# A change to a kernel

A Trainium2 kernel in raw Bass. Each change is traced through the code before it is run; then its result is given, and at the end why.

## The inputs

From the reference program:

~~~python
kernel_name = 'mk_seq_postln_d2_jaxref_r8_32e182'
~~~

The reference program's inputs, by name, type and shape:

~~~text
L0_attn_x: float32 [4, 1024, 128]
L0_attn_qkv_w: float32 [128, 384]
L0_attn_qkv_b: float32 [384]
L0_attn_out_w: float32 [128, 128]
L0_attn_out_b: float32 [128]
L0_attn_g_attn: float32 [128]
L0_attn_b_attn: float32 [128]
L0_attn_g1: float32 [128]
L0_attn_b1: float32 [128]
L0_attn_g2: float32 [128]
L0_attn_b2: float32 [128]
L0_attn_w_ctx: float32 [128, 128]
L0_attn_w_x: float32 [128, 128]
L0_attn_b_inl: float32 [128]
L0_attn_ff_w1: float32 [128, 512]
L0_attn_ff_b1: float32 [512]
L0_attn_ff_w2: float32 [512, 128]
L0_attn_ff_b2: float32 [128]
L0_ffn_weight: float32 [128, 128]
L0_ffn_disha: float32 [64, 128]
L1_attn_Wqkv: float32 [128, 384]
L1_attn_bqkv: float32 [384]
L1_attn_Wout: float32 [128, 128]
L1_attn_bout: float32 [128]
L1_ffn_W1: float32 [128, 512]
L1_ffn_b1: float32 [512]
L1_ffn_W2: float32 [512, 128]
L1_ffn_b2: float32 [128]
~~~

## The kernel

This version passes the check below. Parts that the changes do not touch are left out, as marked.

~~~python
import concourse.bass as bass
from concourse import mybir
from contextlib import ExitStack
F32 = mybir.dt.float32
BF16 = mybir.dt.bfloat16
ALU = mybir.AluOpType
ACT = mybir.ActivationFunctionType
AX_X = mybir.AxisListType.X
P = 128
B, SEQ, D = 4, 1024, 128
H, HD = 16, 8
FF = 512
ITERS = 8
DT = 0.1
EPS = 1e-5
TOK = B * SEQ
TILES = TOK // P
BANK = 512
CH = 512
CT = CH // P
NCH = 4
NLOOP = TOK // (CH * NCH)
# ... lines 23 to 25 left out
PARTS = 3
MROW = NPROD * HD
ROWS = 64
GH = 4
PAIRS = GH // 2
NG = H // GH
QT = SEQ // P
QH = SEQ // CH
NGRP = B * NG
NPER = NGRP * QH
# ... lines 36 to 41 stand in the diff
        if out and part == order[j - 1] + 1:
            out[-1][2] += 1
        else:
            out.append([j, part, 1])
    return out
LOADS = 2 * 16 * (len(part_runs(QPART)) + len(part_runs(KPART)))
W_AT = {}
_at = 0
for _n, _w in (("q0", D), ("k0", D), ("v0", D), ("o0", D), ("ctx", D), ("x", D), ("f1", FF), ("f2", FF),
# ... lines 51 to 58 left out
def chunk_tiles(it, c):
    return bass.ds((it * NCH + c) * CT, CT)
# ... lines 61 to 66 left out
        for n, at in enumerate(range(0, keys, BANK)):
# ... lines 68 to 75 left out
def stage_semaphores(nc, ctx, prefix, taken):
    def sem(n):
        taken.append(ctx.enter_context(nc.semaphore(f"{prefix}_{n}")))
        return taken[-1]
    return sem
def retire(nc, taken):
    with nc.Block() as block:
        @block.sync
        def _(sp):
            for s in taken:
                sp.sem_clear(s)
def load_group(sp, scr, slots, loaded, g):
    b, u = divmod(g, NG)
    for side, order in enumerate((QPART, KPART)):
        for j, part, n in part_runs(order):
            heads = scr[side][part * HD:(part + n) * HD, u * GH:(u + 1) * GH, b * SEQ:(b + 1) * SEQ]\
                .rearrange("d (h two) t -> two d h t", two=2)
            for par in range(2):
                sp.dma_start(slots[side][u][ROWS * par + j * HD:ROWS * par + (j + n) * HD, :, :], heads[par])\
                    .then_inc(loaded[u], 16)
def attention_order(NU, m_ends, k_ends, step_last):
# ... lines 97 to 100 left out
    at = {}
# ... lines 102 to 107 left out
    for m, last in enumerate(step_last):
        first = last if m == 0 or step_last[m - 1] == last - 1 else last - 1
        if first == last:
            put(last + 2, ("weigh", m, 0, 1))
        else:
            put(last + 2, ("weigh", m, 0, 2))
            put(last + 3, ("weigh", m, 1, 2))
    for q in range(NPER):
        put(m_ends[q] - ahead, ("split", q))
        put(m_ends[q] - 1 - ahead + 4, ("turn_max", q))
        put(k_ends[q] + 3, ("evacuate", q))
        put(k_ends[q] + 4, ("turn_out", q))
# ... lines 120 to 126 stand in the diff
    assert len(kunits) == NU
    u_ends = [max(k for k, x in enumerate(units) if x[0] == qh) + 1 for qh in range(QH)]
    s_ends = [max(k for k, x in enumerate(kunits) if steps[x[0]][0] == qh) + 1 for qh in range(QH)]
    m_ends = [g * NU + e for g in range(NGRP) for e in u_ends]
    k_ends = [g * NU + e for g in range(NGRP) for e in s_ends]
    step_end = [max(k for k, x in enumerate(kunits) if x[0] == n) for n in range(NS)]
    step_last = [g * NU + e for g in range(NGRP) for e in step_end]
    first_of = [min(n for n, s in enumerate(steps) if s[0] == qh) for qh in range(QH)]
    last_of = [max(n for n, s in enumerate(steps) if s[0] == qh) for qh in range(QH)]
    diagonal = [causal and kt * P >= qh * CH for qh, kt, _ in steps]
    ND = sum(diagonal)
    PRING = 4
    RING = 3
    MCOLS = GH * CT
    order = attention_order(NU, m_ends, k_ends, step_last)
    ring = [e for e in order if e[0] in ("key", "max", "turn_max", "turn_out")]
# ... lines 143 to 146 left out
    with ExitStack() as ctx:
        def sb(n, shape, dt):
            return ctx.enter_context(nc.sbuf_tensor(f"{name}_{n}", shape, dt))
        sem = stage_semaphores(nc, ctx, name, taken)
# ... lines 151 to 155 left out
        rest = sb("rest", [P, MCOLS], F32)
        parts = [sb(f"parts{i}", [P, 3, MCOLS], BF16) for i in range(2)]
# ... lines 158 to 160 left out
        ps = ctx.enter_context(nc.psum_tensor(f"{name}_ps", [P, 8 * BANK], F32))
# ... lines 162 to 165 left out
        max_rows = [sem(f"max_rows{i}") for i in range(4)]
        (scored, reduced, keyed, exped, masked, weighed, evacuated, out_turned, recips, normed, max_split, split_part,
         max_turned, max_copied, max_stored, v_clear, v_ready, cleared, joined) = (sem(n) for n in (
# ... lines 169 to 171 left out
        @block.sync
        def _(sp):
            def put_max(q):
                g, qh = divmod(q, QH)
                sp.wait_ge(max_copied, q + 1)
                sp.dma_start(scr_m[q, :, :], msp[q % 2][:, :]).then_inc(max_stored, 16)
                sp.wait_ge(max_stored, 16 * (q + 1))
                mine = scr_m[q, :, :].rearrange("(s h two t) c -> two s h t c", s=3, two=2, t=CT)
# ... lines 180 to 187 stand in the diff
                    if g:
                        sp.wait_ge(keyed, g * NU + 1)
                    load_group(sp, scr, slots, loaded, g + 3)
                elif entry[0] == "turn_max":
                    put_max(entry[1])
        @block.gpsimd
        def _(pool):
            def values(g):
                b, u = divmod(g, NG)
                if g >= 2:
                    pool.wait_ge(weighed, NS * (g - 1))
                pool.tensor_copy(vs[g % 2][:, :, :, 0:HD],
                                 v_tm[:, b * QT:(b + 1) * QT, u * GH * HD:(u + 1) * GH * HD]
                                 .rearrange("p t (h d) -> p t h d", d=HD)).then_inc(v_ready, 1)
            def split(q):
                flat, to = negm[q % 2].rearrange("p h t -> p (h t)"), parts[q % 2]
# ... lines 204 to 387 left out
    def __init__(self, ctx, nc, taken, name, roots):
        def sb(n, shape):
            return ctx.enter_context(nc.sbuf_tensor(f"{name}_{n}", shape, F32))
        sem = stage_semaphores(nc, ctx, name, taken)
        self.eps, self.neg_half = roots
        self.bst, self.mv = sb("bst", [P, NCH, CT, 6]), sb("mv", [P, NCH, CT, 2])
        self.ve, self.rs = sb("ve", [P, NCH, CT]), sb("rs", [P, NCH, CT])
        self.stats_in, self.mean_var, self.eps_added, self.rooted, self.done = (
            sem(n) for n in ("stats_in", "mean_var", "eps_added", "rooted", "done"))
    def on_vector(self, dve, n0, before, src, dst):
        def stats(c):
            for t in range(CT):
                last = dve.bn_stats(self.bst[:, c, t, :], src(c)[:, t, :])
            last.then_inc(self.stats_in, 1)
# ... lines 402 to 405 left out
        def scale(c):
            dve.wait_ge(self.rooted, n0 + c + 1)
            for t in range(CT):
                last = dve.tensor_scalar(dst(c)[:, t, :], src(c)[:, t, :], self.mv[:, c, t, 0:1],
                                         self.rs[:, c, t:t + 1], ALU.subtract, ALU.mult)
            last.then_inc(self.done, 1)
# ... lines 412 to 424 left out
    def root(self, pool, n, c):
        pool.wait_ge(self.mean_var, n + 1)
        pool.tensor_tensor(self.ve[:, c, :], self.mv[:, c, :, 1], self.eps[:, 0:CT], ALU.add)\
            .then_inc(self.eps_added, 1)
        pool.wait_ge(self.eps_added, n + 1)
        pool.tensor_tensor(self.rs[:, c, :], self.ve[:, c, :], self.neg_half[:, 0:CT], ALU.pow)\
            .then_inc(self.rooted, 1)
def turn(pe, bank, src, ident):
    for t in range(CT):
        last = pe.transpose(bank[:, t * P:(t + 1) * P], src[:, t * P:(t + 1) * P], ident)
    return last
def tokens_out(pe, bank, src, weight):
    for t in range(CT):
        last = pe.matmul(bank[:, t * P:(t + 1) * P], src[:, t * P:(t + 1) * P], weight, start=True, stop=True)
    return last
class Qkv:
    def __init__(self, ctx, nc, taken, name, wq, wk, wv, bq, bk, bv, scr, slots, loaded, written, v_tm, x32, part):
        sem = stage_semaphores(nc, ctx, name, taken)
        self.w, self.wv = (wq, wk), wv
        self.b, self.bv, self.scr, self.v_tm, self.x32 = (bq, bk), bv, scr, v_tm, x32
        self.part, self.slots, self.loaded, self.written = part, slots, loaded, written
        self.mm = [sem("q_mm"), sem("k_mm")]
        self.ev = [sem("q_ev"), sem("k_ev")]
        self.first = [sem("q_first"), sem("k_first")]
        self.rest1 = [sem("q_rest1"), sem("k_rest1")]
        self.second = [sem("q_second"), sem("k_second")]
        self.parted = [sem("q_parted"), sem("k_parted")]
        self.v_mm, self.v_ev = sem("v_mm"), sem("v_ev")
# ... lines 453 to 484 left out
    def rest(self, eng, s, it):
        for c in range(NCH):
            eng.wait_ge(self.first[s], NCH * it + c + 1)
            eng.tensor_tensor(self.x32[s][:, c, :], self.x32[s][:, c, :], self.part[s][:, c, 0, :], ALU.subtract)\
                .then_inc(self.rest1[s], 1)
        for c in range(NCH):
            eng.wait_ge(self.second[s], NCH * it + c + 1)
            eng.tensor_tensor(self.part[s][:, c, 2, :], self.x32[s][:, c, :], self.part[s][:, c, 1, :],
                              ALU.subtract).then_inc(self.parted[s], 1)
    def values(self, dve, it, bank):
        for c in range(NCH):
            dve.wait_ge(self.v_mm, NCH * it + c + 1)
            dve.tensor_tensor(self.v_tm[:, chunk_tiles(it, c), :], bank[4 + c].rearrange("p (t f) -> p t f", f=P),
                              self.bv.unsqueeze(1).to_broadcast([P, CT, P]), ALU.add).then_inc(self.v_ev, 1)
# ... lines 499 to 515 left out
def rows(t):
    return t.rearrange("p (t f) -> p t f", f=P)
def banks(ps):
    return [ps[:, n * BANK:(n + 1) * BANK] for n in range(8)]
def first_stage(nc, taken, W, C, R, scr, slots, loaded, written, x_in, x_tm, v_tm, ident, roots):
    with ExitStack() as ctx:
        def sb(n, shape=(P, NCH, CH), dt=F32):
            return ctx.enter_context(nc.sbuf_tensor(f"a_{n}", list(shape), dt))
        sem = stage_semaphores(nc, ctx, "a", taken)
        part = [sb(f"part{i}", (P, NCH, PARTS, CH), BF16) for i in range(2)]
        n_tm, xT, q32, k32 = sb("n_tm"), sb("xT"), sb("q32"), sb("k32")
        bank = banks(ctx.enter_context(nc.psum_tensor("a_ps", [P, 8 * BANK], F32)))
        ln = Norm(ctx, nc, taken, "a_ln", roots)
        qkv = Qkv(ctx, nc, taken, "a_qkv", W("q0"), W("k0"), W("v0"), C("bq0"), C("bk0"), R("bv0"),
# ... lines 530 to 533 left out
        def _(sp):
            qkv.on_sync(sp)
        @block.gpsimd
        def _(pool):
# ... lines 538 to 543 left out
        def _(act):
# ... lines 545 to 553 left out
        def _(dve):
            dve.sem_inc(qkv.v_ev, FREE)
            dve.sem_inc(qkv.parted[0], FREE)
            with dve.Fori(0, NLOOP) as it:
                def before(c):
                    dve.wait_ge(x_in[c * CH // SEQ], 16 * (it + 1))
                ln.on_vector(dve, NCH * it, before, lambda c: x_tm[:, chunk_tiles(it, c), :],
                             lambda c: rows(n_tm[:, c, :]))
                qkv.values(dve, it, bank)
                qkv.rest(dve, 0, it)
        @block.tensor
        def _(pe):
            with pe.Fori(0, NLOOP) as it:
                for c in range(NCH):
                    pe.wait_ge(ln.done, NCH * it + c + 1)
# ... lines 569 to 796 stand in the diff
            return ctx.enter_context(nc.sbuf_tensor(f"e_{n}", list(shape), dt))
        sem = stage_semaphores(nc, ctx, "e", taken)
        xb, x1, y3, yb, hT, x4, y4 = (sb(n) for n in "xb x1 y3 yb hT x4 y4".split())
        at, aT = hh = sb("at_hh0"), sb("aT_hh1")
        bank = banks(ctx.enter_context(nc.psum_tensor("e_ps", [P, 8 * BANK], F32)))
        ln5, ln6 = (Norm(ctx, nc, taken, f"e_ln{i}", roots) for i in (5, 6))
        (at_ready, at_turned, aT_ready, o_mm, xb_ready, x1_ready, yb_ready, y3_turned, hT_ready, f_mm, relued, d_mm,
         x4_ready) = (sem(n) for n in ("at_ready at_turned aT_ready o_mm xb_ready x1_ready yb_ready y3_turned "
                                       "hT_ready f_mm relued d_mm x4_ready").split())
        stored = [sem(f"stored{c}") for c in range(NCH)]
        block = ctx.enter_context(nc.Block())
        @block.sync
        def _(sp):
            for c in range(NCH):
                sp.sem_inc(stored[c], FREE)
# ... lines 812 to 819 left out
        def _(pool):
# ... lines 821 to 859 left out
            def norm(ln, n0, before, src, dst):
                ln.on_vector(dve, n0, before, lambda c: rows(src[:, c, :]), lambda c: rows(dst[:, c, :]))
# ... lines 862 to 879 left out
        def _(pe):
            pe.sem_inc(d_mm, FREE)
            with pe.Fori(0, NLOOP) as it:
# ... lines 883 to 894 left out
                def down(c):
                    pe.wait_ge(relued, FREE + 4 * (n0 + c) + 4)
                    for i in range(CT):
                        for j in range(4):
                            last = pe.matmul(bank[c][:, i * P:(i + 1) * P], hh[c % 2][:, j, i * P:(i + 1) * P],
                                             W("g2")[:, j * P:(j + 1) * P], start=j == 0, stop=j == 3)
                    last.then_inc(d_mm, 1)
# ... lines 902 to 912 left out
def two_layer_kernel(nc, x, w_pack, c_pack, r_pack, out):
    scr = [nc.dram_tensor(f"scr_{n}", [PARTS * HD, H, TOK], BF16, kind="Internal").ap() for n in ("q0", "k0", "q1", "k1")]
    scr_m = [nc.dram_tensor(f"scr_m{i}", [NPER, 3 * GH * CT, P], BF16, kind="Internal").ap() for i in range(2)]
    with ExitStack() as ctx:
        def sb(n, shape, dt=F32):
            return ctx.enter_context(nc.sbuf_tensor(n, shape, dt))
        def sem(n):
            return ctx.enter_context(nc.semaphore(n))
        def words(t):
            return t.rearrange("p h t -> p (h t)").bitcast(F32)
        x_tm = sb("x_tm", [P, TILES, D])
        v_tm = sb("v_tm", [P, TILES, D])
        attn_tm = sb("attn_tm", [P, TILES, D])
        w_sb = sb("w_sb", [P, W_COLS])
# ... lines 927 to 939 stand in the diff
        def C(n):
# ... lines 941 to 948 stand in the diff
        W_FIRST = 3 * D
        with nc.Block() as block:
            @block.sync
            def _(sp):
                for b in range(B):
                    if b >= len(x_in):
                        sp.wait_ge(x_in[b % len(x_in)], 16 * (b // len(x_in)))
                    sp.dma_start(x_tm[:, b * QT:(b + 1) * QT, :],
                                 x[b, :, :].rearrange("(n p) d -> p n d", p=P)).then_inc(x_in[b % len(x_in)], 16)
                sp.dma_start(w_sb[:, W_FIRST:], w_pack[:, W_FIRST:]).then_inc(w_in, 16)
                sp.wait_ge(cut_out, 2)
                sp.wait_ge(id_ready, 1)
                for par in range(2):
                    for j in range(2):
                        for to, of in ((mask2, mask_neg), (id2, ident_bf)):
                            sp.dma_start(to[ROWS * par:ROWS * (par + 1), j, :], of[ROWS * j:ROWS * (j + 1), :])\
                                .then_inc(halved, 16)
                sp.wait_ge(halved, 8 * 16)
            @block.scalar
            def _(act):
# ... lines 969 to 975 left out
            def _(pool):
                pool.memset(ident[:, :], 0.0).then_inc(blank, 1)
                pool.memset(mask_neg[:, :], 0.0).then_inc(blank, 1)
                pool.memset(roots[0][:, :], EPS)
                pool.memset(roots[1][:, :], -0.5)
                pool.wait_ge(blank, 2)
                pool.affine_select(out=ident[:, :], in_=ident[:, :], compare_op=ALU.not_equal, fill=1.0, base=0,
                                   pattern=[[-1, P]], channel_multiplier=1).then_inc(cut_out, 1)
                pool.affine_select(out=mask_neg[:, :], in_=mask_neg[:, :], compare_op=ALU.is_ge, fill=-3.0e38, base=0,
                                   pattern=[[-1, P]], channel_multiplier=1).then_inc(cut_out, 1)
            @block.vector
            def _(dve):
                for u in range(NG):
                    dve.memset(words(slots[1][u][:, :, :]), BF16_ONES)
                dve.wait_ge(cut_out, 1)
# ... lines 991 to 1008 stand in the diff
    import numpy as np
    import concourse.bacc as bacc
    from concourse import mybir as mb
    from concourse.bass_utils import run_bass_kernel_spmd
    a = {n: np.asarray(v) for n, v in inputs.items()}
    def by_dim(w):
        return w.reshape(w.shape[:-1] + (H, HD)).swapaxes(-1, -2).reshape(w.shape)
    def parts0(w):
# ... lines 1017 to 1030 left out
    bq1, bk1, bv1 = parts1(a["L1_attn_bqkv"])
# ... lines 1032 to 1038 left out
    for name, v in (("x", a["L0_attn_x"]), ("w_pack", w_pack), ("c_pack", c_pack), ("r_pack", r_pack)):
        v = np.ascontiguousarray(v)
        arrays[f"in_{name}"] = v
        args.append(nc.dram_tensor(f"in_{name}", v.shape, mb.dt.from_np(v.dtype), kind="ExternalInput").ap())
    args.append(nc.dram_tensor("out_0", (B, SEQ, D), mb.dt.float32, kind="ExternalOutput").ap())
# ... lines 1044 to 1046 left out
~~~

## The check

Each version is built for the chip and then run in the instruction-level simulator with its race detector on. The run must end, and the outputs must be finite and agree with the reference within bounds. A version can fail by a data race, a semaphore race, a deadlock, NaN or inf, wrong values, a read of memory that it has not written, or a refusal by the build. The simulator fills memory that was never written with NaN and refuses most reads of bytes that still belong to an earlier tile.

## Change 1, to the kernel above

~~~diff
--- before.py
+++ after.py
@@ -36,6 +36,7 @@
 SCALE = 1.0 / float(HD) ** 0.5
 BF16_ONES = 1.0 + 0x3F80 / 2 ** 23
 FREE = 1
+LAG = 5
 def part_runs(order):
     out = []
     for j, part in enumerate(order):
@@ -120,7 +121,7 @@
     kinds = ("split", "key", "max", "weigh", "evacuate", "turn_max", "turn_out")
     out = [e for t in sorted(at) for e in sorted(at[t], key=lambda e: (kinds.index(e[0]), e[1:]))]
     return out
-def attention(nc, taken, name, causal, scr, scr_m, slots, loaded, written, v_tm, attn_tm, ident, mask2, id2, ident_bf):
+def attention(nc, taken, name, causal, scr, scr_m, slots, loaded, written, written_all, v_tm, attn_tm, ident, mask2, id2, ident_bf):
     steps, units = key_steps(causal), max_units(causal)
     kunits = key_units(steps)
     NS, NU = len(steps), len(units)
@@ -180,8 +181,8 @@
                 for par in range(2):
                     dst = Qs[g % NG][ROWS * par + MROW:ROWS * par + MROW + 3, :, qh * CH:(qh + 1) * CH]
                     sp.dma_start(dst.rearrange("p h (t c) -> p h t c", c=P), mine[par]).then_inc(max_rows[q % 4], 16)
-            for c in range(NCH):
-                sp.wait_ge(written[c], 2 * 16 * NLOOP + FREE)
+            for s in written:
+                sp.wait_ge(s, written_all)
             for entry in order:
                 if entry[0] == "key" and entry[1] % NU == 0 and entry[1] // NU + 3 < NGRP:
                     g = entry[1] // NU
@@ -569,228 +570,296 @@
                     pe.wait_ge(qkv.ev[1], FREE + NCH * it)
                     turn(pe, bank[c], n_tm[:, c, :], ident).then_inc(n_turned, 1)
                 qkv.pe(pe, it, x_ready, xT, bank)
-def middle_stage(nc, taken, W, C, R, scr, slots, loaded, written, x_tm, v_tm, attn_tm, ident, roots,
-                 wx_step, w_lin):
+def wave(steps, lag):
+    order = [(i + lag * b, b, name) for i, name in enumerate(steps) for b in range(B)]
+    return [(name, b) for _, b, name in sorted(order)]
+class RowNorm:
+    def __init__(self, ctx, nc, taken, name, roots):
+        def sb(n, shape):
+            return ctx.enter_context(nc.sbuf_tensor(f"{name}_{n}", shape, F32))
+        sem = stage_semaphores(nc, ctx, name, taken)
+        self.eps, self.neg_half = roots
+        self.bst, self.mv = sb("bst", [P, B, QT, 6]), sb("mv", [P, B, QT, 2])
+        self.ve, self.rs = sb("ve", [P, B, QT]), sb("rs", [P, B, QT])
+        self.stats_in, self.mean_var, self.eps_added, self.rooted, self.done = (
+            sem(n) for n in ("stats_in", "mean_var", "eps_added", "rooted", "done"))
+    def stats(self, dve, b, src):
+        for t in range(QT):
+            last = dve.bn_stats(self.bst[:, b, t, :], src[:, t * P:(t + 1) * P])
+        last.then_inc(self.stats_in, 1)
+        dve.wait_ge(self.stats_in, b + 1)
+        for t in range(QT):
+            last = dve.bn_aggr(self.mv[:, b, t, :], self.bst[:, b, t, :])
+        last.then_inc(self.mean_var, 1)
+    def root(self, pool, b):
+        pool.wait_ge(self.mean_var, b + 1)
+        pool.tensor_tensor(self.ve[:, b, :], self.mv[:, b, :, 1], self.eps[:, 0:QT], ALU.add).then_inc(self.eps_added, 1)
+        pool.wait_ge(self.eps_added, b + 1)
+        pool.tensor_tensor(self.rs[:, b, :], self.ve[:, b, :], self.neg_half[:, 0:QT], ALU.pow).then_inc(self.rooted, 1)
+    def scale(self, dve, b, src, dst):
+        dve.wait_ge(self.rooted, b + 1)
+        for t in range(QT):
+            last = dve.tensor_scalar(dst[:, t * P:(t + 1) * P], src[:, t * P:(t + 1) * P], self.mv[:, b, t, 0:1],
+                                     self.rs[:, b, t:t + 1], ALU.subtract, ALU.mult)
+        last.then_inc(self.done, 1)
+def turn_batch(pe, bank, src, ident):
+    for t in range(QT):
+        last = pe.transpose(bank[:, t * P:(t + 1) * P], src[:, t * P:(t + 1) * P], ident)
+    return last
+def batch_mm(pe, bank, weight, src, start=True):
+    for i in range(QH):
+        last = pe.matmul(bank[:, i * CH:(i + 1) * CH], weight, src[:, i * CH:(i + 1) * CH], start=start, stop=True,
+                         skip_group_check=not start)
+    return last
+def batch_tokens_out(pe, bank, src, weight):
+    for t in range(QT):
+        last = pe.matmul(bank[:, t * P:(t + 1) * P], src[:, t * P:(t + 1) * P], weight, start=True, stop=True)
+    return last
+BETA = (1.0 - DT) ** 0.5
+def middle_stage(nc, taken, W, C, R, scr, slots, loaded, written, x_tm, v_tm, attn_tm, ident, roots, wx_of, w_lin):
+    steps = (["turn_attn", "out", "turn_out", "scale1", "turn1", "ctx"] + [("scan", k) for k in range(ITERS)]
+             + ["turn_xs", "scale2", "turn2"] + [("up", j) for j in range(4)] + [("down", i) for i in range(4)]
+             + ["scale3", "turn3", "lin", "scale4", "turn4", "q", "k", "v"])
+    order = wave(steps, LAG)
+    up_b = 1.0 - DT * DT
     with ExitStack() as ctx:
-        def sb(n, shape=(P, NCH, CH), dt=F32):
+        def sb(n, shape, dt=F32):
             return ctx.enter_context(nc.sbuf_tensor(f"m_{n}", list(shape), dt))
         sem = stage_semaphores(nc, ctx, "m", taken)
-        pool3 = ctx.enter_context(nc.sbuf_tensor("m_n_x2_xx", [P, 3, NCH, CH], F32))
-        n_tm = pool3[:, 0, :, :]
-        x2 = y2p = pool3[:, 1, :, :]
-        xx = pool3[:, 2, :, :]
-        parts = pool3[:, :, :, :].rearrange("p a c t -> p (a c t)").bitcast(BF16)
-        parts = parts.rearrange("p (s c j t) -> p s c j t", s=2, c=NCH, j=PARTS)
-        part = [parts[:, s, :, :, :] for s in range(2)]
-        both = ctx.enter_context(nc.sbuf_tensor("m_u_t", [P, 2, NCH, CH], F32))
-        at = u = both[:, 0, :, :]
-        aT = t = both[:, 1, :, :]
-        hh = [both[:, i, :, :] for i in range(2)]
-        cT = hT = sb("cT_hT")
-        x1 = x3 = sb("x1_x3")
-        xs = y1 = sb("xs_y1")
-        w = y2 = sb("w_y2")
-        bank = banks(ctx.enter_context(nc.psum_tensor("m_ps", [P, 8 * BANK], F32)))
-        ln1, ln2, ln3, ln4 = (Norm(ctx, nc, taken, f"m_ln{i}", roots) for i in range(1, 5))
-        qkv = Qkv(ctx, nc, taken, "m_qkv", W("q1"), W("k1"), W("v1"), C("bq1"), C("bk1"), R("bv1"),
-                  scr, slots, loaded, written, v_tm, (hh[0], hh[1]), part)
-        (at_ready, at_turned, aT_ready, c_mm, cT_ready, c_turned, x1_ready, n1_turned, xs_ready, z_ready,
-         tanhed, lagged, sped, moved, xs_turned, xb_ready, x2_ready, xx_ready, n2_turned, hT_ready, f_mm, gelued,
-         o_mm, x3_ready, y1_turned, y1T_ready, lin_mm, y2p_ready, y2_turned, y2T_ready, y2_kept) = (sem(n) for n in (
-             "at_ready at_turned aT_ready c_mm cT_ready c_turned x1_ready n1_turned xs_ready z_ready tanhed lagged "
-             "sped moved xs_turned xb_ready x2_ready xx_ready n2_turned hT_ready f_mm gelued o_mm x3_ready y1_turned "
-             "y1T_ready lin_mm y2p_ready y2_turned y2T_ready y2_kept").split())
+        three = sb("three", (P, B, 3, SEQ))
+        flat = lambda t, b: t[:, b * QT:(b + 1) * QT, :].rearrange("p t f -> p (t f)")
+        aT = n_tm = u = [three[:, b, 0, :] for b in range(B)]
+        ring = [[three[:, b, 1 + i, :] for i in range(2)] for b in range(B)]
+        y1 = [three[:, b, 1, :] for b in range(B)]
+        tT = sb("cT_hT", (P, B, SEQ))
+        cT = cx = hT = yT = [tT[:, b, :] for b in range(B)]
+        attn = x1 = x3 = r1q = [flat(attn_tm, b) for b in range(B)]
+        xx = r1k = [flat(v_tm, b) for b in range(B)]
+        xs_tm = [flat(x_tm, b) for b in range(B)]
+        parts = three[:, :, :, :].rearrange("p b a t -> p b (a t)").bitcast(BF16)
+        parts = parts.rearrange("p b (s j t) -> p b s j t", s=2, j=PARTS)
+        hh = [[ring[b][0], ring[b][1], x1[b], n_tm[b]] for b in range(B)]
+        ps = ctx.enter_context(nc.psum_tensor("m_ps", [P, 8 * BANK], F32))
+        bank = [ps[:, 2 * b * BANK:2 * (b + 1) * BANK] for b in range(B)]
+        ln1, ln2, ln3, ln4 = (RowNorm(ctx, nc, taken, f"m_ln{i}", roots) for i in range(1, 5))
+        (at_turned, aT_ready, c_mm, cT_ready, c_turned, x1_ready, n1_turned, xs_ready, ctx_mm, cx_ready, xs_turned,
+         x2_ready, xb_ready, xx_ready, n2_turned, hT_ready, o_mm, x3_ready, y1_turned, y1T_ready, lin_mm, y2_turned,
+         y2T_ready, v_mm, v_ready) = (sem(n) for n in (
+             "at_turned aT_ready c_mm cT_ready c_turned x1_ready n1_turned xs_ready ctx_mm cx_ready xs_turned "
+             "x2_ready xb_ready xx_ready n2_turned hT_ready o_mm x3_ready y1_turned y1T_ready lin_mm y2_turned "
+             "y2T_ready v_mm v_ready").split())
+        f_mm, gelued = sem("f_mm"), sem("gelued")
+        assert LAG >= 4 and 2 * LAG >= ITERS
+        z_ready, tanhed, refilled, moved, lagged = (
+            [sem(f"{n}{i}") for i in range(2)] for n in "z_ready tanhed refilled moved lagged".split())
+        s_mm, s_first, s_rest, s_second, s_parted = (
+            [sem(f"{s}_{n}") for s in "qk"] for n in "mm first rest second parted".split())
         block = ctx.enter_context(nc.Block())
         @block.sync
         def _(sp):
-            qkv.on_sync(sp)
+            for name, b in order:
+                if name == "v":
+                    for s in range(2):
+                        sp.wait_ge(s_parted[s], b + 1)
+                        dst = scr[s][:, :, b * SEQ:(b + 1) * SEQ]
+                        sp.dma_start(dst.rearrange("(j d) h t -> (d h) j t", d=HD), parts[:, b, s, :, :])\
+                            .then_inc(written[b], 16)
+                    if b == 0:
+                        sp.wait_ge(written[0], 32)
+                        for g in range(NG - 1):
+                            load_group(sp, scr, slots, loaded, g)
+            for b in range(B):
+                sp.wait_ge(written[b], 32)
         @block.gpsimd
         def _(pool):
-            pool.sem_inc(qkv.parted[1], FREE)
-            with pool.Fori(0, NLOOP) as it:
-                n0 = NCH * it
-                for c in range(NCH):
-                    ln1.root(pool, n0 + c, c)
-                for c in range(NCH):
-                    for i in range(NCH):
-                        if c == 0:
-                            pool.wait_ge(written[i], FREE + 2 * 16 * it)
-                    pool.tensor_tensor(rows(xx[:, c, :]), x_tm[:, chunk_tiles(it, c), :],
-                                       R("fb2").unsqueeze(1).to_broadcast([P, CT, P]), ALU.add)\
-                        .then_inc(xb_ready, 1)
-                for k in range(ITERS):
-                    for c in range(NCH):
-                        m = (ITERS * it + k) * NCH + c
-                        pool.wait_ge(tanhed, m + 1)
-                        if k:
-                            pool.wait_ge(moved, m - NCH + 1)
-                        pool.tensor_tensor((t if k else w)[:, c, :], u[:, c, :], xs[:, c, :], ALU.subtract)\
-                            .then_inc(lagged, 1)
-                for c in range(NCH):
-                    pool.wait_ge(x2_ready, n0 + c + 1)
-                    pool.wait_ge(xb_ready, n0 + c + 1)
-                    pool.tensor_tensor(xx[:, c, :], xx[:, c, :], x2[:, c, :], ALU.add).then_inc(xx_ready, 1)
-                for c in range(NCH):
-                    ln2.root(pool, n0 + c, c)
-                for c in range(NCH):
-                    ln3.root(pool, n0 + c, c)
-                for c in range(NCH):
-                    ln4.root(pool, n0 + c, c)
-                qkv.rest(pool, 1, it)
+            for name, b in order:
+                if name == "turn_attn":
+                    pool.tensor_tensor(rows(xx[b]), rows(xs_tm[b]), R("fb2").unsqueeze(1).to_broadcast([P, QT, P]),
+                                       ALU.add).then_inc(xb_ready, 1)
+                elif name == "turn_out":
+                    ln1.root(pool, b)
+                elif name == "turn_xs":
+                    ln2.root(pool, b)
+                    pool.wait_ge(x2_ready, b + 1)
+                    pool.wait_ge(xb_ready, b + 1)
+                    pool.tensor_tensor(xx[b], xx[b], x1[b], ALU.add).then_inc(xx_ready, 1)
+                elif name == ("down", 3):
+                    ln3.root(pool, b)
+                elif name == "lin":
+                    ln4.root(pool, b)
         @block.scalar
         def _(act):
-            act.sem_inc(qkv.ev[0], FREE)
-            act.sem_inc(qkv.ev[1], FREE)
-            with act.Fori(0, NLOOP) as it:
-                n0 = NCH * it
-                for c in range(NCH):
-                    act.wait_ge(qkv.parted[0], FREE + n0)
-                    act.activation(rows(at[:, c, :]), attn_tm[:, chunk_tiles(it, c), :], ACT.Copy)\
-                        .then_inc(at_ready, 1)
-                for c in range(NCH):
-                    act.wait_ge(at_turned, n0 + c + 1)
-                    act.wait_ge(qkv.parted[1], FREE + n0)
-                    act.activation(aT[:, c, :], bank[c], ACT.Copy).then_inc(aT_ready, 1)
-                for c in range(NCH):
-                    act.wait_ge(c_mm, n0 + c + 1)
-                    act.activation(cT[:, c, :], bank[4 + c], ACT.Identity, bias=C("bo0")).then_inc(cT_ready, 1)
-                for c in range(NCH):
-                    act.wait_ge(n1_turned, n0 + c + 1)
-                    act.activation(xs[:, c, :], bank[4 + c], ACT.Identity, bias=C("b1"), scale=C("g1"))\
-                        .then_inc(xs_ready, 1)
-                for k in range(ITERS):
-                    for c in range(NCH):
-                        m = (ITERS * it + k) * NCH + c
-                        act.wait_ge(z_ready, m + 1)
-                        act.activation(u[:, c, :], bank[c], ACT.Tanh, bias=C("b_inl")).then_inc(tanhed, 1)
-                for c in range(NCH):
-                    act.wait_ge(n2_turned, n0 + c + 1)
-                    act.activation(hT[:, c, :], bank[c], ACT.Identity, bias=C("b2"), scale=C("g2"))\
-                        .then_inc(hT_ready, 1)
-                for c in range(NCH):
-                    for j in range(4):
-                        act.wait_ge(f_mm, 4 * (n0 + c) + j + 1)
-                        if c >= 2:
-                            act.wait_ge(o_mm, n0 + c - 1)
-                        act.activation(hh[c % 2][:, j, :], bank[4 + j], ACT.Gelu, bias=C(f"f{j}"))\
-                            .then_inc(gelued, 1)
-                for c in range(NCH):
-                    act.wait_ge(y1_turned, n0 + c + 1)
-                    act.activation(hT[:, c, :], bank[4 + c], ACT.Copy).then_inc(y1T_ready, 1)
-                for c in range(NCH):
-                    act.wait_ge(y2_turned, n0 + c + 1)
-                    act.activation(hT[:, c, :], bank[4 + c], ACT.Copy).then_inc(y2T_ready, 1)
-                    act.activation(x_tm[:, chunk_tiles(it, c), :], rows(y2[:, c, :]), ACT.Copy).then_inc(y2_kept, 1)
-                act.wait_ge(ln4.done, n0 + NCH)
-                qkv.act(act, it, bank)
+            for name, b in order:
+                if name == "turn_attn":
+                    act.wait_ge(at_turned, b + 1)
+                    act.activation(aT[b], bank[b], ACT.Copy).then_inc(aT_ready, 1)
+                elif name == "out":
+                    act.wait_ge(c_mm, b + 1)
+                    act.activation(cT[b], bank[b], ACT.Identity, bias=C("bo0")).then_inc(cT_ready, 1)
+                elif name == "turn1":
+                    act.wait_ge(n1_turned, b + 1)
+                    act.activation(ring[b][0], bank[b], ACT.Identity, bias=C("b1"), scale=C("g1")).then_inc(xs_ready, 1)
+                elif name == "ctx":
+                    act.wait_ge(ctx_mm, b + 1)
+                    act.activation(cx[b], bank[b], ACT.Copy).then_inc(cx_ready, 1)
+                elif name[0] == "scan":
+                    k = name[1]
+                    act.wait_ge(z_ready[b % 2], ITERS * (b // 2) + k + 1)
+                    if k:
+                        act.wait_ge(moved[b % 2], ITERS * (b // 2) + k)
+                    act.activation(u[b], bank[b], ACT.Tanh, bias=C("b_inl")).then_inc(tanhed[b % 2], 1)
+                    if k < ITERS - 1:
+                        act.wait_ge(tanhed[b % 2], ITERS * (b // 2) + k + 1)
+                        act.activation(bank[b], cx[b], ACT.Copy).then_inc(refilled[b % 2], 1)
+                elif name == "turn2":
+                    act.wait_ge(n2_turned, b + 1)
+                    act.activation(hT[b], bank[b], ACT.Identity, bias=C("b2"), scale=C("g2")).then_inc(hT_ready, 1)
+                elif name[0] == "up":
+                    j = name[1]
+                    act.wait_ge(f_mm, 4 * b + j + 1)
+                    if j == 2:
+                        act.wait_ge(xx_ready, b + 1)
+                    act.activation(hh[b][j], bank[b], ACT.Gelu, bias=C(f"f{j}")).then_inc(gelued, 1)
+                elif name == "turn3":
+                    act.wait_ge(y1_turned, b + 1)
+                    act.activation(yT[b], bank[b], ACT.Copy).then_inc(y1T_ready, 1)
+                elif name == "turn4":
+                    act.wait_ge(y2_turned, b + 1)
+                    act.activation(yT[b], bank[b], ACT.Copy).then_inc(y2T_ready, 1)
+                elif name in ("q", "k"):
+                    s = "qk".index(name)
+                    act.wait_ge(s_mm[s], b + 1)
+                    act.activation(parts[:, b, s, 0, :], bank[b], ACT.Identity, bias=C(f"b{name}1")).then_inc(s_first[s], 1)
+                    act.wait_ge(s_rest[s], b + 1)
+                    act.activation(parts[:, b, s, 1, :], (r1q, r1k)[s][b], ACT.Copy).then_inc(s_second[s], 1)
         @block.vector
         def _(dve):
-            def norm(ln, n0, before, src, dst):
-                ln.on_vector(dve, n0, before, lambda c: rows(src[:, c, :]), lambda c: rows(dst[:, c, :]))
-            dve.sem_inc(qkv.v_ev, FREE)
-            dve.sem_inc(qkv.parted[0], FREE)
-            with dve.Fori(0, NLOOP) as it:
-                n0 = NCH * it
-                def before_ln1(c):
-                    dve.wait_ge(c_turned, n0 + c + 1)
-                    dve.tensor_tensor(rows(x1[:, c, :]), rows(bank[c]), x_tm[:, chunk_tiles(it, c), :], ALU.add)\
-                        .then_inc(x1_ready, 1)
-                    dve.wait_ge(x1_ready, n0 + c + 1)
-                for c in range(NCH):
-                    dve.wait_ge(written[c], FREE + 2 * 16 * it)
-                norm(ln1, n0, before_ln1, x1, n_tm)
-                for k in range(ITERS):
-                    for c in range(NCH):
-                        m = (ITERS * it + k) * NCH + c
-                        dve.wait_ge(lagged, m + 1)
-                        if k:
-                            dve.scalar_tensor_tensor(out=w[:, c, :], in0=w[:, c, :], scalar=1.0 - DT, in1=t[:, c, :],
-                                                     op0=ALU.mult, op1=ALU.add).then_inc(sped, 1)
-                            dve.wait_ge(sped, ((ITERS - 1) * it + k - 1) * NCH + c + 1)
-                        dve.scalar_tensor_tensor(out=xs[:, c, :], in0=w[:, c, :], scalar=DT * DT, in1=xs[:, c, :],
-                                                 op0=ALU.mult, op1=ALU.add).then_inc(moved, 1)
-                def before_ln2(c):
-                    dve.wait_ge(xs_turned, n0 + c + 1)
-                    dve.tensor_tensor(x2[:, c, :], bank[4 + c], x1[:, c, :], ALU.add).then_inc(x2_ready, 1)
-                    dve.wait_ge(x2_ready, n0 + c + 1)
-                norm(ln2, n0, before_ln2, x2, n_tm)
-                def before_ln3(c):
-                    dve.wait_ge(o_mm, n0 + c + 1)
-                    dve.wait_ge(xx_ready, n0 + c + 1)
-                    dve.tensor_tensor(x3[:, c, :], bank[c], xx[:, c, :], ALU.add).then_inc(x3_ready, 1)
-                    dve.wait_ge(x3_ready, n0 + c + 1)
-                norm(ln3, n0, before_ln3, x3, y1)
-                def before_ln4(c):
-                    dve.wait_ge(lin_mm, n0 + c + 1)
-                    dve.tensor_tensor(y2p[:, c, :], bank[c], y1[:, c, :], ALU.add).then_inc(y2p_ready, 1)
-                    dve.wait_ge(y2p_ready, n0 + c + 1)
-                norm(ln4, n0, before_ln4, y2p, y2)
-                qkv.values(dve, it, bank)
-                qkv.rest(dve, 0, it)
+            for name, b in order:
+                if name == "turn_out":
+                    dve.wait_ge(c_turned, b + 1)
+                    dve.tensor_tensor(x1[b], bank[b], xs_tm[b], ALU.add).then_inc(x1_ready, 1)
+                    dve.wait_ge(x1_ready, b + 1)
+                    ln1.stats(dve, b, x1[b])
+                elif name == "scale1":
+                    ln1.scale(dve, b, x1[b], n_tm[b])
+                elif name == "ctx":
+                    dve.wait_ge(xs_ready, b + 1)
+                    dve.tensor_scalar(ring[b][1], ring[b][0], up_b / BETA, None, ALU.mult)\
+                        .then_inc(lagged[b % 2], 1)
+                elif name[0] == "scan":
+                    k = name[1]
+                    now, then = ring[b][k % 2], ring[b][(k + 1) % 2]
+                    dve.wait_ge(tanhed[b % 2], ITERS * (b // 2) + k + 1)
+                    dve.wait_ge(lagged[b % 2], ITERS * (b // 2) + k + 1)
+                    dve.scalar_tensor_tensor(out=then, in0=u[b], scalar=DT * DT / BETA ** (k + 1), in1=then,
+                                             op0=ALU.mult, op1=ALU.add).then_inc(moved[b % 2], 1)
+                    if k < ITERS - 1:
+                        dve.wait_ge(moved[b % 2], ITERS * (b // 2) + k + 1)
+                        dve.scalar_tensor_tensor(out=now, in0=then, scalar=(2.0 - DT - DT * DT) / BETA, in1=now,
+                                                 op0=ALU.mult, op1=ALU.subtract).then_inc(lagged[b % 2], 1)
+                elif name == "turn_xs":
+                    dve.wait_ge(xs_turned, b + 1)
+                    dve.scalar_tensor_tensor(out=x1[b], in0=bank[b], scalar=BETA ** ITERS, in1=x1[b],
+                                             op0=ALU.mult, op1=ALU.add).then_inc(x2_ready, 1)
+                    dve.wait_ge(x2_ready, b + 1)
+                    ln2.stats(dve, b, x1[b])
+                elif name == "scale2":
+                    ln2.scale(dve, b, x1[b], n_tm[b])
+                elif name == ("down", 3):
+                    dve.wait_ge(o_mm, b + 1)
+                    dve.wait_ge(xx_ready, b + 1)
+                    dve.tensor_tensor(x3[b], bank[b], xx[b], ALU.add).then_inc(x3_ready, 1)
+                    dve.wait_ge(x3_ready, b + 1)
+                    ln3.stats(dve, b, x3[b])
+                elif name == "scale3":
+                    ln3.scale(dve, b, x3[b], y1[b])
+                elif name == "lin":
+                    dve.wait_ge(lin_mm, b + 1)
+                    ln4.stats(dve, b, bank[b])
+                elif name == "scale4":
+                    dve.wait_ge(xb_ready, b + 1)
+                    ln4.scale(dve, b, bank[b], xs_tm[b])
+                elif name in ("q", "k"):
+                    s = "qk".index(name)
+                    rest = (r1q, r1k)[s][b]
+                    dve.wait_ge(s_first[s], b + 1)
+                    dve.scalar_tensor_tensor(out=rest, in0=bank[b], scalar=C(f"b{name}1"), in1=parts[:, b, s, 0, :],
+                                             op0=ALU.add, op1=ALU.subtract).then_inc(s_rest[s], 1)
+                    if name == "k":
+                        for s in range(2):
+                            dve.wait_ge(s_second[s], b + 1)
+                            dve.tensor_tensor(parts[:, b, s, 2, :], (r1q, r1k)[s][b], parts[:, b, s, 1, :], ALU.subtract)\
+                                .then_inc(s_parted[s], 1)
+                elif name == "v":
+                    dve.wait_ge(v_mm, b + 1)
+                    dve.wait_ge(s_parted[1], b + 1)
+                    dve.tensor_tensor(rows(r1k[b]), rows(bank[b]), R("bv1").unsqueeze(1).to_broadcast([P, QT, P]), ALU.add)\
+                        .then_inc(v_ready, 1)
         @block.tensor
         def _(pe):
-            with pe.Fori(0, NLOOP) as it:
-                n0 = NCH * it
-                for c in range(NCH):
-                    pe.wait_ge(at_ready, n0 + c + 1)
-                    pe.wait_ge(qkv.ev[1], FREE + n0)
-                    turn(pe, bank[c], at[:, c, :], ident).then_inc(at_turned, 1)
-                for c in range(NCH):
-                    pe.wait_ge(aT_ready, n0 + c + 1)
-                    pe.wait_ge(qkv.v_ev, FREE + n0)
-                    pe.matmul(bank[4 + c], W("o0"), aT[:, c, :], start=True, stop=True).then_inc(c_mm, 1)
-                for c in range(NCH):
-                    pe.wait_ge(cT_ready, n0 + c + 1)
-                    turn(pe, bank[c], cT[:, c, :], ident).then_inc(c_turned, 1)
-                for c in range(NCH):
-                    pe.wait_ge(ln1.done, n0 + c + 1)
-                    turn(pe, bank[4 + c], n_tm[:, c, :], ident).then_inc(n1_turned, 1)
-                for c in range(NCH):
-                    pe.wait_ge(xs_ready, n0 + c + 1)
-                    pe.matmul(bank[c], W("ctx"), cT[:, c, :], start=True, stop=False)
-                    pe.matmul(bank[c], W("x"), xs[:, c, :], start=False, stop=True).then_inc(z_ready, 1)
-                for k in range(ITERS - 1):
-                    for c in range(NCH):
-                        if k:
-                            pe.wait_ge(sped, ((ITERS - 1) * it + k - 1) * NCH + c + 1)
-                        else:
-                            pe.wait_ge(lagged, ITERS * n0 + c + 1)
-                        pe.matmul(bank[c], wx_step, w[:, c, :], start=False, stop=True, skip_group_check=True)\
-                            .then_inc(z_ready, 1)
-                for c in range(NCH):
-                    pe.wait_ge(moved, (ITERS * it + ITERS - 1) * NCH + c + 1)
-                    turn(pe, bank[4 + c], xs[:, c, :], ident).then_inc(xs_turned, 1)
-                for c in range(NCH):
-                    pe.wait_ge(ln2.done, n0 + c + 1)
-                    turn(pe, bank[c], n_tm[:, c, :], ident).then_inc(n2_turned, 1)
-                def down(c):
-                    pe.wait_ge(gelued, 4 * (n0 + c) + 4)
-                    for i in range(CT):
+            for name, b in order:
+                if name == "turn_attn":
+                    turn_batch(pe, bank[b], attn[b], ident).then_inc(at_turned, 1)
+                elif name == "out":
+                    pe.wait_ge(aT_ready, b + 1)
+                    batch_mm(pe, bank[b], W("o0"), aT[b]).then_inc(c_mm, 1)
+                elif name == "turn_out":
+                    pe.wait_ge(cT_ready, b + 1)
+                    turn_batch(pe, bank[b], cT[b], ident).then_inc(c_turned, 1)
+                elif name == "turn1":
+                    pe.wait_ge(ln1.done, b + 1)
+                    turn_batch(pe, bank[b], n_tm[b], ident).then_inc(n1_turned, 1)
+                elif name == "ctx":
+                    pe.wait_ge(xs_ready, b + 1)
+                    batch_mm(pe, bank[b], W("ctx"), cT[b]).then_inc(ctx_mm, 1)
+                elif name[0] == "scan":
+                    k = name[1]
+                    if k == 0:
+                        pe.wait_ge(cx_ready, b + 1)
+                    else:
+                        pe.wait_ge(refilled[b % 2], (ITERS - 1) * (b // 2) + k)
+                        pe.wait_ge(moved[b % 2], ITERS * (b // 2) + k)
+                    batch_mm(pe, bank[b], wx_of[k], ring[b][k % 2], start=False).then_inc(z_ready[b % 2], 1)
+                elif name == "turn_xs":
+                    pe.wait_ge(moved[b % 2], ITERS * (b // 2 + 1))
+                    turn_batch(pe, bank[b], ring[b][0], ident).then_inc(xs_turned, 1)
+                elif name == "turn2":
+                    pe.wait_ge(ln2.done, b + 1)
+                    turn_batch(pe, bank[b], n_tm[b], ident).then_inc(n2_turned, 1)
+                elif name[0] == "up":
+                    j = name[1]
+                    if j == 0:
+                        pe.wait_ge(hT_ready, b + 1)
+                    else:
+                        pe.wait_ge(gelued, 4 * b + j)
+                    batch_mm(pe, bank[b], W("f1")[:, j * P:(j + 1) * P], hT[b]).then_inc(f_mm, 1)
+                elif name[0] == "down":
+                    pe.wait_ge(gelued, 4 * b + 4)
+                    for t in (2 * name[1], 2 * name[1] + 1):
                         for j in range(4):
-                            last = pe.matmul(bank[c][:, i * P:(i + 1) * P], hh[c % 2][:, j, i * P:(i + 1) * P],
+                            last = pe.matmul(bank[b][:, t * P:(t + 1) * P], hh[b][j][:, t * P:(t + 1) * P],
                                              W("f2")[:, j * P:(j + 1) * P], start=j == 0, stop=j == 3)
-                    last.then_inc(o_mm, 1)
-                pe.wait_ge(x2_ready, n0 + NCH)
-                for c in range(NCH):
-                    pe.wait_ge(hT_ready, n0 + c + 1)
-                    for j in range(4):
-                        if c:
-                            pe.wait_ge(gelued, 4 * (n0 + c - 1) + j + 1)
-                        pe.matmul(bank[4 + j], W("f1")[:, j * P:(j + 1) * P], hT[:, c, :], start=True, stop=True)\
-                            .then_inc(f_mm, 1)
-                    if c:
-                        down(c - 1)
-                down(NCH - 1)
-                for c in range(NCH):
-                    pe.wait_ge(ln3.done, n0 + c + 1)
-                    turn(pe, bank[4 + c], y1[:, c, :], ident).then_inc(y1_turned, 1)
-                for c in range(NCH):
-                    pe.wait_ge(y1T_ready, n0 + c + 1)
-                    tokens_out(pe, bank[c], hT[:, c, :], w_lin).then_inc(lin_mm, 1)
-                for c in range(NCH):
-                    pe.wait_ge(ln4.done, n0 + c + 1)
-                    turn(pe, bank[4 + c], y2[:, c, :], ident).then_inc(y2_turned, 1)
-                qkv.pe(pe, it, y2T_ready, hT, bank)
+                    if name[1] == 3:
+                        last.then_inc(o_mm, 1)
+                elif name == "turn3":
+                    pe.wait_ge(ln3.done, b + 1)
+                    turn_batch(pe, bank[b], y1[b], ident).then_inc(y1_turned, 1)
+                elif name == "lin":
+                    pe.wait_ge(y1T_ready, b + 1)
+                    batch_tokens_out(pe, bank[b], yT[b], w_lin).then_inc(lin_mm, 1)
+                elif name == "turn4":
+                    pe.wait_ge(ln4.done, b + 1)
+                    turn_batch(pe, bank[b], xs_tm[b], ident).then_inc(y2_turned, 1)
+                elif name in ("q", "k"):
+                    s = "qk".index(name)
+                    if s == 0:
+                        pe.wait_ge(y2T_ready, b + 1)
+                    else:
+                        pe.wait_ge(s_rest[0], b + 1)
+                    batch_mm(pe, bank[b], W(f"{name}1"), yT[b]).then_inc(s_mm[s], 1)
+                elif name == "v":
+                    pe.wait_ge(s_rest[1], b + 1)
+                    batch_tokens_out(pe, bank[b], yT[b], W("v1")).then_inc(v_mm, 1)
 def last_stage(nc, taken, W, C, R, out, x_tm, attn_tm, ident, roots):
     with ExitStack() as ctx:
         def sb(n, shape=(P, NCH, CH), dt=F32):
@@ -927,13 +996,13 @@
         c_sb = sb("c_sb", [P, len(C_AT)])
         r_sb = sb("r_sb", [P, len(R_AT), D])
         slots = [[sb(f"{side}s{u}", [P, PAIRS, SEQ], BF16) for u in range(NG)] for side in "QK"]
-        wx_step = sb("wx_step", [P, D])
+        wx = sb("wx", [P, ITERS - 1, D])
         w_lin = sb("w_lin", [P, D])
         ident = sb("ident", [P, P])
         ident_bf = sb("ident_bf", [P, P], BF16)
         mask_neg = sb("mask_neg", [P, P], BF16)
         mask2, id2 = sb("mask2", [P, 2, P], BF16), sb("id2", [P, 2, P], BF16)
-        roots = [sb("eps", [P, CT]), sb("neg_half", [P, CT])]
+        roots = [sb("eps", [P, QT]), sb("neg_half", [P, QT])]
         def W(n):
             at, width = W_AT[n]
             return w_sb[:, at:at + width]
@@ -941,8 +1010,8 @@
             return c_sb[:, C_AT[n]:C_AT[n] + 1]
         def R(n):
             return r_sb[:, R_AT[n], :]
-        w_first_in, w_in, small_in, blank, cut_out, id_ready, halved = (sem(n) for n in (
-            "w_first_in w_in small_in blank cut_out id_ready halved").split())
+        w_first_in, w_in, small_in, blank, cut_out, id_ready, halved, lin_added = (sem(n) for n in (
+            "w_first_in w_in small_in blank cut_out id_ready halved lin_added").split())
         x_in = [sem(f"x_in{i}") for i in range(B // NLOOP)]
         loaded = [[sem(f"loaded{layer}_{u}") for u in range(NG)] for layer in range(2)]
         written = [[sem(f"written{layer}_{c}") for c in range(NCH)] for layer in range(2)]
@@ -991,18 +1060,21 @@
                 dve.tensor_copy(ident_bf[:, :], ident[:, :]).then_inc(id_ready, 1)
         taken = []
         first_stage(nc, taken, W, C, R, scr[0:2], slots, loaded[0], written[0], x_in, x_tm, v_tm, ident[:, :], roots)
-        attention(nc, taken, "l0", True, scr[0:2], scr_m[0], slots, loaded[0], written[0], v_tm, attn_tm,
+        attention(nc, taken, "l0", True, scr[0:2], scr_m[0], slots, loaded[0], written[0], 2 * 16 * NLOOP + FREE, v_tm, attn_tm,
                   ident[:, :], mask2, id2, ident_bf[:, :])
         retire(nc, taken)
         with nc.Block() as block:
             @block.vector
             def _(dve):
                 dve.wait_ge(w_in, 16)
-                dve.tensor_scalar(wx_step[:, :], W("x"), DT * DT, None, ALU.mult)
-                dve.tensor_tensor(w_lin[:, :], W("lin"), W("dis"), ALU.add)
+                for k in range(1, ITERS):
+                    dve.tensor_scalar(wx[:, k - 1, :], W("x"), BETA ** k, None, ALU.mult)
+                dve.tensor_tensor(w_lin[:, :], W("lin"), W("dis"), ALU.add).then_inc(lin_added, 1)
+                dve.wait_ge(lin_added, 1)
+                dve.tensor_tensor(w_lin[:, :], w_lin[:, :], ident[:, :], ALU.add)
         middle_stage(nc, [], W, C, R, scr[2:4], slots, loaded[1], written[1], x_tm, v_tm, attn_tm, ident[:, :],
-                     roots, wx_step[:, :], w_lin[:, :])
-        attention(nc, [], "l1", False, scr[2:4], scr_m[1], slots, loaded[1], written[1], v_tm, attn_tm,
+                     roots, [W("x")] + [wx[:, k, :] for k in range(ITERS - 1)], w_lin[:, :])
+        attention(nc, [], "l1", False, scr[2:4], scr_m[1], slots, loaded[1], written[1], 2 * 16, v_tm, attn_tm,
                   ident[:, :], mask2, id2, ident_bf[:, :])
         last_stage(nc, [], W, C, R, out, x_tm, attn_tm, ident[:, :], roots)
 def kernel(**inputs):
~~~

### Trace

1. The hunks in order:
- `LAG = 5`; `attention` gains `written_all` and waits `for s in written: sp.wait_ge(s, written_all)`.
- `middle_stage` is rewritten: `wave`, `RowNorm`, and SBUF `three` [P,4,3,1024] and `tT` [P,4,1024]. Views onto `attn_tm`, `v_tm` and `x_tm` replace private buffers, each batch gets two PSUM banks, and about 67 semaphores are used.
- `wx` [P,7,128] replaces `wx_step`, `roots` widen from 4 to 8 columns, and `lin_added` is new.
- The preparatory block scales `W("x")` by `BETA ** k` and adds `ident` into `w_lin`. The calls pass `2*16*NLOOP+FREE` for l0 and `2*16` for l1.

2. Order. There are 33 steps: turn_attn 0, ctx 5, scan 6..13, turn_xs 14, up 17..20, down 21..24, lin 27, q 30, k 31, v 32. Batch b is shifted by 5b. Equal (position, b) pairs never occur, so `sorted` never compares a string with a tuple. Batch 0's ups end at 20 and batch 1's begin at 22, so `f_mm` and `gelued` counts of 4b+j+1 come in batch order. Batches 0 and 2 share `z_ready[0]`: scans 6..13, then 16..23, so `ITERS * (b // 2) + k + 1` counts cleanly. One engine raises each of these semaphores, in queue order.

3. Could the engines wait in a cycle? In scan k, PE waits for `refilled` and `moved` from scan k-1. ACT waits for `z_ready` of this step and `moved` of k-1. DVE waits for `tanhed` of this step and `lagged` from k-1 (or from ctx). `refilled` rises 7 times per batch, matching `(ITERS - 1) * (b // 2) + k`. `lagged` rises 1+7 = 8 times, and `moved` and `tanhed` 8 each. In q, ACT raises `s_first`, DVE raises `s_rest`, and ACT then waits for `s_rest`. In k, DVE waits for both `s_second` after raising `s_rest[1]`. Pool at turn_xs needs `x2_ready` and `mean_var` from the same step. Every wait points to the same or an earlier step, with a consistent order inside a step, so no cycle forms.

4. PSUM seeding: does `start=False` land on ACT-written data? `batch_mm(pe, bank[b], W("ctx"), cT[b])` uses start=True over the full 512 columns and 128 partitions of each bank, setting every bit. ScalarE writes leave the bits alone, as the Trainium skill's PSUM page says, and a matmul without `first_mm` adds where they are set. No matmul with start=True falls in this batch's banks until turn_xs. Trip k=0 adds to ctx in place; k=1 adds to the refilled `cx`; k=7 likewise, with no refill after it. The refill waits for its own `tanhed`, and PE waits for `refilled`. `cx` itself is ordered through `cx_ready`, PE and `z_ready` back to ACT.

5. Recurrence. The old code gives x' = (2-DT-DT²)x - (1-DT)x_prev + DT²u, with a first step (1-DT²)x0 + DT²u. With y_k = x_k/BETA^k and BETA² = 1-DT, the previous term's factor becomes exactly 1, matching `op1=ALU.subtract`. `up_b / BETA` and `DT * DT / BETA ** (k + 1)` match. `wx_of` has W("x") plus 7 scaled copies, 8 in all. k=0 writes ring1, k=7 writes ring0, and turn_xs reads `ring[b][0]` with `BETA ** ITERS`. The values are those of the old scan.

6. Ring hazards. DVE overwrites `now` = ring[k%2], which PE read in scan k; `z_ready`, `tanhed` and DVE's wait order it. `then` was read by PE in k-1, ordered earlier by the same chain. The second DVE operation waits for `moved` before reading `then`. `u` is rewritten by ACT only after `moved`. These close.

7. Aliases in `three` and the token buffers. `n_tm` overwrites `aT` after PE's out matmul (c_mm, cT_ready, c_turned). `x1` overwrites `attn` after PE's turn, by that chain. Can `hh[b][2]`, which is `x1[b]`, be clobbered too early? At j==2 ACT waits for `xx_ready`, Pool's last read of x1; DVE's reads precede `ln2.done`, turn2 and the ups. `hh[b][3]` is `n_tm`, read by turn2, closed through `n2_turned`. DVE overwrites x3 only after `o_mm`, which sits on the last down matmul; the skill's TensorE page says matmuls finish in program order. `y1` replaces hh[0] after that too.

8. `parts`: 12288 bytes per batch. The q half covers region 0 and half of region 1; the k half covers the rest. The last readers there are the downs and turn3's transpose of y1, both ahead of the q matmul through `y1_turned`. `r1q` overwrites x3 after ln3 has read it. `r1k` overwrites xx after x3 was formed. `v` writes `v_tm` only after `s_parted[1]`, whose operation followed `s_second[1]`, so ACT's and DVE's reads have ended. The remainder (bank + bias) - part0, then - part1, is the three-part split.

9. Bank reuse between PE steps. out waits `aT_ready`, turn_out `cT_ready`, turn1 `ln1.done`, ctx `xs_ready`, scan 0 `cx_ready`. Turn_xs waits the eighth `moved`, which follows the last Tanh's read; turn2 waits `ln2.done`. Each up waits `hT_ready` or the previous gelu, and down waits all four. turn3 waits `ln3.done`, lin `y1T_ready`, turn4 `ln4.done` after both bank readers, q `y2T_ready`, k `s_rest[0]`, v `s_rest[1]`. Every wait follows the last reader, and ACT and DVE never hold the same bank together: `s_first` precedes DVE's remainder. In down, each token tile's group ends before the next start clears bits, so no open sum is lost.

10. LayerNorm 4 reads PSUM directly. `w_lin` includes the identity, so lin yields y1 + y1(lin+dis). `lin_added` is waited before the in-place addition. `scale4` writes x_tm after Pool's `xb_ready` and DVE's own earlier x1 addition; turn4 waits `ln4.done`. The `[P, QT]` roots are memset whole. Pool touches no PSUM, and each DVE operation has at most one PSUM tensor.

11. DMA. Each `written[b]` gets 2 × 16 = 32. `sp.wait_ge(written[0], 32)` precedes loads of groups 0..2, all batch 0. The l1 attention waits 32 on each, without the old FREE, and no FREE increment remains in the stage. The view `(j d) h t -> (d h) j t` has d step H*TOK and h step TOK, so it merges and matches 128 partitions. DVE's `s_parted` follows both ACT parts.

12. Space and semaphores. Old private middle buffers held 72 KiB; `three` and `tT` hold 64 KiB, with norms up 2.5 KiB. Persistent growth is about 3 KiB through `wx`, which every later stage carries; the attention total rests partly on lines left out. Semaphores grow by about three.

13. Forecast: the riskiest access is accumulation onto the ACT-refilled bank, closed by the start=True ctx matmul and the `refilled` wait. The shared `x1`/`hh[2]` buffer is closed by `xx_ready`. No fault follows from the printed lines; a pass is expected, with residual doubt on space.

Verdict before the run: it passes the check (chance of passing: 84 in 100).

### Result

The version passed the check. It also gave the right result on a Trainium2 chip.

## Why change 1 passed

A near version failed with a data race:

~~~text
RaceCondition: Single-core race (core 0)
WRITE(l1_vs0) without proper synchronization with prior op READ(m_three) that updates written1_2 to 32, but this WRITE only waited on written1_2 >= 0. The prior op is SDMA packets on HWDGE queue of SP (qSPDynamicHW) engines 0,1,2,3,4,5,6,7,8,9,10,11,12,13,14,15 (#396 on engine 0).
Prior Instruction I-8832 :  SP DMACopy wait:S[m_k_parted]>=3 out=[dt.bfloat16@scr_k1_set+2048:[[4096, 128], [524288, 3], [1, 1024]]] in=[dt.bfloat16@m_three_set+15360:[[24576, 128], [1024, 3], [1, 1024]]] queue=qSPDynamicHW mode=Copy oob_is_err=True cce_op=AluOpType.bypass single_packet=False ant_dge_precooked=True  update:S[written1_2]+=16
[cut]
~~~

From that version to this one (the hunks that bear on the fault; 6 others are left out):

~~~diff
--- before.py
+++ after.py
@@ -667,4 +669,6 @@
                         for g in range(NG - 1):
                             load_group(sp, scr, slots, loaded, g)
+            for b in range(B):
+                sp.wait_ge(written[b], 32)
         @block.gpsimd
         def _(pool):
~~~

`m_three` lives in `middle_stage`'s `ExitStack`, so its bytes can be given to later tensors. The easiest place to break is a late store of `parts`, a view of `three`. `l1` attention waits `written_all` only in its own sync block, while Pool's `values` fills `vs[g % 2]` with no printed wait on `written` (the lines that call it are left out, and the printed part of the message does not name the writing instruction).

The near version shows the gap. Its message pairs a write of `l1_vs0` with the read of `m_three` by DMA I-8832, which raises `written1_2` to 32; the writer "only waited on written1_2 >= 0". Offset 15360 is 2·6144 + 3072, the k half of batch 2. The near version lacks the closing loop over `written`, which in this version is the middle stage's only wait on `written[1]` to `written[3]`.

This version ends the sync block with `for b in range(B): sp.wait_ge(written[b], 32)`, so SP does not leave the block before both 16-count stores of each batch have finished. The skill's DMA page gives the rule: only the full increment shows that a DMA has finished. The message shows that leaving the block without it does not order the store. The printed hunk adds only the loop over `written`; the 6 other hunks are not shown. That the loop alone suffices, with the other edits undone, is not run. The chip run also gave the right result.

The trace in hindsight. The forecast was right, but the trace never reached the riskiest place. Step 11 came nearest: it counted 32 per `written[b]` and noted that `l1` attention waits 32. It did not say that this wait sits on SP alone, nor that `m_three`'s bytes return to `l1_vs0`, nor did it name the closing loop `sp.wait_ge(written[b], 32)`. Step 13 picked the refilled bank and `x1`/`hh[2]` instead, both soundly closed.

The result settles the doubt on space in step 12, which rested partly on left-out lines, and the semaphore growth there.

To carry over. When a stage with its own scoped SBUF ends in DMA stores on the sync queue, check that a wait for every store's full semaphore count comes before the block ends, or else that each engine that writes the reused bytes is ordered behind such a wait, since a wait on the next stage's sync queue does not by itself hold another engine that writes the reused bytes.
